# A change to a kernel

A Trainium2 kernel in raw Bass. Each change is traced through the code before it is run; then its result is given, and at the end why.

## The inputs

From the reference program:

~~~python
kernel_name = 'mk_perceiver_d1_seqx_r4_7cbc0b'
~~~

The reference program's inputs, by name, type and shape:

~~~text
x: float32 [32, 32, 256]
ctx_768: float32 [32, 257, 192]
mask_BxS2_bf1: bool [32, 257]
L0_xattn_Wq: float32 [256, 256]
L0_xattn_Wk: float32 [192, 256]
L0_xattn_Wv: float32 [192, 256]
L0_xattn_Wo: float32 [256, 256]
L0_attn_w_qkvff: float32 [1280, 256]
L0_attn_w_gated: float32 [256, 256]
L0_attn_b_gated: float32 [256]
L0_attn_w_proj: float32 [256, 256]
L0_attn_b_proj: float32 [256]
L0_attn_gn_w: float32 [256]
L0_attn_gn_b: float32 [256]
L0_attn_w_ff: float32 [256, 512]
L0_attn_rms_w: float32 [256]
L0_ffn_W1: float32 [1024, 256]
L0_ffn_b1: float32 [1024]
L0_ffn_W2: float32 [256, 1024]
L0_ffn_b2: float32 [256]
~~~

## The kernel

This version passes the check below. Parts that the changes do not touch are left out, as marked.

~~~python
from contextlib import ExitStack
import numpy as np
import concourse.bass as bass
from concourse import mybir
F32, F16, BF16, U8 = mybir.dt.float32, mybir.dt.float16, mybir.dt.bfloat16, mybir.dt.uint8
ALU = mybir.AluOpType
ACT = mybir.ActivationFunctionType
AX_X = mybir.AxisListType.X
B, S, C = 32, 32, 256
M, CC = 257, 192
H, HD = 16, 16
G, A = 4, 4
MF = 256
TB = 4
T = B // TB
P = 128
KR = CC - P
FF = 1024
BIG = 2.0 ** 126
HUGE = 3.0e38
# ... lines 21 to 37 stand in the diff
ORDER = [(step, slot) for step in JOBS for slot in JOBS[step]]
JOB_COUNT = {place: number for number, place in enumerate(ORDER)}
TERNARY = {11: (0, 0), 12: (0, 1), 13: (1, 0), 14: (1, 1)}
FIRST_STEP = {15: "XT", 16: "Q"}
def job_of(t, slot, inside):
    if not inside and (t, slot) in JOB_COUNT:
        return JOB_COUNT[t, slot], *JOBS[t][slot]
    return None
def placed(t, b, later, inside):
    tile, place = t + (b + later) // TB, (b + later) % TB
    return (tile, place) if inside or 0 <= tile < T else None
def due(plan, slot, t, inside):
    first = not inside and t == 0
    if first and FIRST_STEP.get(slot) in [name for stages in plan.values() for name, _ in stages]:
        yield FIRST_STEP[slot], 1
    for name, lag in plan.get(slot, []):
        if first and name in FIRST_STEP.values():
            continue
        if inside or 0 <= t - lag < T:
            yield name, t - lag
def run_steps(engine, step):
    for t in range(3):
        step(t)
    with engine.Fori(3, T - 1) as t:
        step(t, True)
    for t in range(T - 1, T + 3):
        step(t)
def need(engine, semaphore, value):
    if isinstance(value, int) and value <= 0:
        return
    engine.wait_ge(semaphore, value)
def apart(engine, *waits):
    waits = [w for w in waits if not (isinstance(w[1], int) and w[1] <= 0)]
    for semaphore, value in waits:
        engine.wait_ge(semaphore, value)
    if any(not isinstance(value, int) for _, value in waits):
        engine.sem_inc(PASSED[engine], 1)
def block_kernel(nc, d, out, vl_dram, mask_dram):
    with ExitStack() as ctx:
# ... lines 77 to 81 left out
        def sem(name):
            if name not in sems:
                sems[name] = ctx.enter_context(nc.semaphore(name))
            return sems[name]
# ... lines 86 to 104 left out
        w2_n = sb("w2_n", [P, 2, FF])
# ... lines 106 to 111 left out
        b1 = sb("b1", [P, 8])
# ... lines 113 to 121 left out
        w2_t = sb("w2_t", [P, 2, FF], F16)
        below = sb("below", [P, 2 * FF], F16)
        scratch = sb("scratch", [P, 2 * FF])
        w1 = sb("w1", [P, 2, FF], F16)
# ... lines 126 to 130 left out
        last_n = sb("last_n", [B, CC])
        last_t = sb("last_t", [P, 2, B])
        k_last = sb("k_last", [P, 2, B])
        v_last = sb("v_last", [B, C])
        vl = sb("vl", [P, B, 64])
        xq = sb("xq", [P, C])
        q_stats = sb("q_stats", [P, 6])
# ... lines 138 to 145 left out
        mask_u8 = sb("mask_u8", [B, M], U8)
        mask_all = sb("mask_all", [B, M], BF16)
# ... lines 148 to 173 left out
        nrm = sb("nrm", [P, 1])
# ... lines 175 to 181 left out
        gate = sb("gate", [P, 2, P])
# ... lines 183 to 198 left out
        y_rstd = sb("y_rstd", [P, TB * G])
# ... lines 200 to 210 left out
        f_hi = sb("f_hi", [P, 2, P], F16)
        f_lo = sb("f_lo", [P, 2, P], F16)
        h_g = w1_n[:, 0:4, :].rearrange("p k (i n) -> p (k i) n", i=2)
# ... lines 214 to 223 left out
        r0, r1 = p_r[:, 0:512], p_r[:, 512:1024]
# ... lines 225 to 235 left out
        def _(sp):
# ... lines 237 to 249 left out
                src = d["ctx"][bass.ds(n, 1), 0:MF, :].rearrange("o (j p) c -> p (o j) c", p=P)
                sp.dma_start(ctx_s[:, b, :, 0:CC], src).then_inc(sem(f"ctx_in{b}"), 16)
                sp.dma_start(ctx_s[:, b, :, CC:], src[:, :, P:CC]).then_inc(sem(f"ctx_in{b}"), 16)
            def load_mask(t, b):
                n = 4 * t + b
                need(sp, sem("masked"), 4 * (n - 3))
                sp.dma_start(mask_b[:, b, :], mask_dram[bass.ds(n, 1), :].broadcast_to([P, M])
                             ).then_inc(sem(f"mask_in{b}"), 16)
            def load_xq(t):
                need(sp, sem("xnq_ready"), t)
                sp.dma_start(xq[:, :], x_rows[bass.ds(t * P, P), :]).then_inc(sem("xq_in"), 16)
            load_xq(0)
            for b in range(TB):
                load_context(0, b)
            sp.wait_ge(sem("mask_ready"), 1)
            sp.dma_start(mask_dram[:, :], mask_all[:, :]).then_inc(sem("mask_out"), 16)
            sp.wait_ge(sem("mask_out"), 16)
            for b in range(TB):
                load_mask(0, b)
            sp.wait_ge(sem("v_last_ready"), 1)
            sp.dma_start(vl_dram[:, :], v_last[:, :]).then_inc(sem("vl_out"), 16)
            sp.wait_ge(sem("vl_out"), 16)
            def load_last_values(first, last):
                for a in range(A):
                    sp.dma_start(vl[32 * a:32 * a + 32, first:last, :],
                                 vl_dram[first:last, 64 * a:64 * a + 64].unsqueeze(0).broadcast_to([S, last - first, 64])
                                 ).then_inc(sem("vl_in"), 16)
            load_last_values(0, TB)
            load_xq(1)
            sp.dma_start(rms[:, :], d["rms"].rearrange("(k p) -> p k", p=P)).then_inc(sem("w_in0"), 16)
            sp.dma_start(qkvff_n[:, :, :], d["qkvff"].rearrange("(k p) n -> p k n", p=P)).then_inc(sem("w_in0"), 16)
            sp.dma_start(gated_n[:, :, :], d["gated"].rearrange("(k p) n -> p k n", p=P)).then_inc(sem("w_in1"), 16)
            sp.dma_start(w1_n[:, :, :], d["w1"].rearrange("(k p) n -> p k n", p=P)).then_inc(sem("w_in2"), 16)
            sp.dma_start(w2_n[:, :, :], d["w2"].rearrange("(k p) n -> p k n", p=P)).then_inc(sem("w_in2"), 16)
            for a in range(A):
                sp.dma_start(wo[64 * (a // 2):64 * (a // 2) + 64, a % 2, :],
                             d["wo"].rearrange("(g a e) n -> g a e n", g=G, a=A)[:, a, :, :]
                             ).then_inc(sem("wo_in"), 16)
            sp.dma_start(ff_n[:, :, :], d["wff"].rearrange("(k p) n -> p k n", p=P)).then_inc(sem("w_in3"), 16)
            for i in range(2):
                for a in range(A):
                    at = P * (a % 2) + 64 * (a // 2)
                    src = d["proj"][P * i:P * i + P, :].rearrange("p (g a e) -> p a g e", g=G, a=A)[:, a, :, :]
                    sp.dma_start(proj_n[:, i, at:at + 64].rearrange("p (g e) -> p g e", g=G), src
                                 ).then_inc(sem("w_in3"), 16)
            for name, tile in (("cos_t", cos_t), ("sin_t", sin_t)):
                sp.dma_start(tile[:, :], d[name]).then_inc(sem("tab_in"), 16)
            sp.dma_start(decay[:, :, :], d["decay"].rearrange("p (h n) -> p h n", h=2)).then_inc(sem("tab_in"), 16)
            for name, tile in (("b_proj", b_proj), ("b2", b2)):
                sp.dma_start(tile[:, :], d[name].unsqueeze(0).broadcast_to([P, C])).then_inc(sem("tab_in"), 16)
            sp.dma_start(b1[:, :], d["b1"].rearrange("(k p) -> p k", p=P)).then_inc(sem("tab_in"), 16)
            for name, tile in (("b_gate", b_gate), ("gn_w", gn_w), ("gn_b", gn_b)):
                for a in range(A):
                    sp.dma_start(tile[64 * (a // 2):64 * (a // 2) + 64, a % 2:a % 2 + 1],
                                 d[name].rearrange("(g a e) -> g a e", g=G, a=A)[:, a, :].unsqueeze(2)
                                 ).then_inc(sem("vec_in"), 16)
            load_last_values(TB, B)
            sp.sem_inc(sem("out_free"), 16)
            def step(t, inside=False):
                for b in range(TB):
                    if b == 0 and (inside or 0 < t < T - 1):
                        load_xq(t + 1)
                    if b == 0 and (inside or 0 <= t - 1 < T):
                        need(sp, sem("x1_ready"), t - 1)
                        sp.dma_start(xr[:, :], x_rows[bass.ds((t - 1) * P, P), :]).then_inc(sem("xr_in"), 16)
                    if inside or t + 1 < T:
                        load_context(t + 1, b)
                        load_mask(t + 1, b)
                    if b == 2 and (inside or 0 <= t - 3 < T):
                        sp.wait_ge(sem("y_ready"), t - 2)
                        sp.dma_start(out[bass.ds((t - 3) * P, P), :], y_out[:, :]).then_inc(sem("out_free"), 16)
            run_steps(sp, step)
            sp.wait_ge(sem("out_free"), 16 * (T + 1))
        @blk.tensor
        def _(pe):
            PASSED[pe] = sem("pe_passed")
            mm = nc.tensor.matmul
            pe.wait_ge(sem("ident_in"), 16)
            pe.wait_ge(sem("last_in"), 16)
            nc.tensor.transpose(r0[:, 0:B], last_n[:, 0:P], ident[0:B, 0:B])
            nc.tensor.transpose(r0[0:KR, B:2 * B], last_n[:, P:CC], ident[0:B, 0:B]).then_inc(sem("last_tr"), 1)
            pe.wait_ge(sem("wkv_in"), 96)
            pe.wait_ge(sem("last_t_ready"), 2)
            for m in range(2):
                mm(r1[:, B * m:B * m + B], wkv32[:, 0, P * m:P * m + P], last_t[:, 0, :], start=True, stop=False)
                mm(r1[:, B * m:B * m + B], wkv32[0:64, 1, P * m:P * m + P], last_t[0:64, 1, :], start=False, stop=True)
            mm(r1[0:B, 256:512], last_t[:, 0, :], wkv32[:, 2, :], start=True, stop=False)
            mm(r1[0:B, 256:512], last_t[0:64, 1, :], wkv32[0:64, 3, :], start=False, stop=True).then_inc(sem("last_kv"), 1)
# ... lines 338 to 347 left out
            def keys(t, b):
# ... lines 349 to 351 left out
                if isinstance(t, int) and n == 0:
                    pe.wait_ge(sem("wkv_split"), 2)
                need(pe, sem("v_lo_ready"), n)
                for m in range(2):
                    o = p_kv[:, 256 * m:256 * m + 256]
                    c = slice(P * m, P * m + P)
                    mm(o, wkv_hi[:, 0, c], c_hi[:, par, 0:2, :], start=True, stop=False)
                    mm(o, wkv_lo[:, 0, c], c_hi[:, par, 0:2, :], start=False, stop=False)
                    mm(o, wkv_hi[:, 0, c], c_lo[:, par, :, :], start=False, stop=False)
                    mm(o, wkv_hi[:, 1, c], c_hi[:, par, 2:4, :], start=False, stop=False)
                    last = mm(o, wkv_lo[0:64, 1, c], c_hi[0:64, par, 2:4, :], start=False, stop=True)
                last.then_inc(sem("k_done"), 1)
            def values(t, b):
                n, par = 4 * t + b, b % 2
                pe.wait_ge(sem("kt_ready"), n + 1)
                for j in range(2):
                    o = p_kv[:, 256 * j:256 * j + 256]
                    mm(o, c_hi[:, par, j, :], wkv_hi[:, 2, :], start=True, stop=False)
                    mm(o, c_hi[:, par, j, :], wkv_lo[:, 2, :], start=False, stop=False)
                    mm(o, c_lo[:, par, j, :], wkv_hi[:, 2, :], start=False, stop=False)
                    mm(o, c_hi[:, par, 2 + j, :], wkv_hi[:, 3, :], start=False, stop=False)
                    last = mm(o, c_hi[0:64, par, 2 + j, :], wkv_lo[0:64, 3, :], start=False, stop=True)
                last.then_inc(sem("v_done"), 1)
            def scores(t, b, g):
# ... lines 376 to 381 left out
                rows = slice(64 * half, 64 * half + 64)
                mm(p_s[half][:, 0:M], qbd[rows, m, b, :, :], k_t[rows, par, m, :],
# ... lines 384 to 397 left out
            def attend(t, b, pair):
# ... lines 399 to 405 left out
                for i in range(2):
                    g = 2 * pair + i
                    for j in range(2):
                        mm(p_o[:, P * g:P * g + P], p_hi[:, pair, 2 * i + j, :], v_s[:, b, j, g, :, :],
                           start=(j == 0), stop=False)
                        last = mm(p_o[:, P * g:P * g + 64], p_lo[:, pair, 2 * i + j, :], v_s[:, b, j, g, 0, :],
                                  start=False, stop=(j == 1))
                last.then_inc(sem("pv_done"), 1)
            def heads_transposed(o, rows):
                for b in range(TB):
                    for pair in range(2):
                        half = slice(64 * pair, 64 * pair + 64)
                        last = mm(o[half, 64 * b:64 * b + 64], rows[b], ident[:, half], start=True, stop=True)
                return last
            def OT(u):
                apart(pe, (sem("oc_ready"), 2 * u + 2), (sem("y_ready"), u - 1))
                last = heads_transposed(r1, [o_c[:, b, :] for b in range(TB)])
                last.then_inc(sem("ot_done"), 1)
            def WO(u):
                if isinstance(u, int) and u == 0:
                    pe.wait_ge(sem("wo_in"), 64)
                pe.wait_ge(sem("ot_ready"), u + 1)
                for h in range(2):
                    last = mm(r1[:, 0:C], o_t[:, h, :, :], wo[:, h, :], start=(h == 0), stop=(h == 1))
                last.then_inc(sem("wo_done"), 1)
            def T3(u):
                pe.wait_ge(sem("f_xn_ready"), u + 1)
                if isinstance(u, int) and u + 1 == T:
                    pe.wait_ge(sem("y_ready"), u)
                else:
                    pe.wait_ge(sem("x1_ready"), u + 2)
                for k in range(2):
                    last = nc.tensor.transpose(r1[:, P * k:P * k + P], f_xn[:, P * k:P * k + P], ident[:, :])
                last.then_inc(sem("t3_done"), 1)
            def XT(u):
                pe.wait_ge(sem("xnq_ready"), u + 1)
                need(pe, sem("q_t_ready"), u)
                need(pe, sem("y_ctr_ready"), u - 2)
                for k in range(2):
                    last = nc.tensor.transpose(r0[:, P * k:P * k + P], xnq[:, P * k:P * k + P], ident[:, :])
                last.then_inc(sem("xt_done"), 1)
            def Q(u):
                pe.wait_ge(sem("xq_t_ready"), u + 1)
                for m in range(2):
                    for k in range(2):
# ... lines 451 to 471 stand in the diff
                need(pe, sem("x2_ready"), u)
                if isinstance(u, int) and u == 0:
                    pe.wait_ge(sem("q_t_ready"), 3)
                for k in range(2):
                    nc.tensor.transpose(r0[:, P * k:P * k + P], xn[:, P * k:P * k + P], ident[:, :])
                for k in range(2):
                    last = nc.tensor.transpose(r0[:, 256 + P * k:256 + P * k + P], xu[:, P * k:P * k + P], ident[:, :])
                last.then_inc(sem("tr_done"), 1)
            def three(o, cols):
                for k in range(2):
                    mm(o, x_hi[:, 2 + k, :], qkvff_hi[:, k, cols], start=(k == 0), stop=False)
                    mm(o, x_hi[:, 2 + k, :], qkvff_lo[:, k, cols], start=False, stop=False)
                    last = mm(o, x_lo[:, 2 + k, :], qkvff_hi[:, k, cols], start=False, stop=(k == 1))
                return last
            def QK(u):
                pe.wait_ge(sem("x_hi_ready"), u + 1)
                pe.wait_ge(sem("x_lo_ready"), u + 1)
                need(pe, sem("f_lo_ready"), u)
                three(r1[:, :], slice(0, 2 * C)).then_inc(sem("qk_done"), 1)
            def GA(u):
                for h in range(2):
                    o = r0[:, P * h:P * h + P]
                    for k in range(2):
                        w_hi, w_lo = gated_hi[:, k, P * h:P * h + P], gated_lo[:, k, P * h:P * h + P]
                        mm(o, w_hi, x_hi[:, k, :], start=(k == 0), stop=False)
                        mm(o, w_lo, x_hi[:, k, :], start=False, stop=False)
                        last = mm(o, w_hi, x_lo[:, k, :], start=False, stop=(k == 1))
                last.then_inc(sem("g_done"), 1)
            def VR(u):
                pe.wait_ge(sem("qk_taken"), 3 * (u + 1))
                three(r1[:, 0:C], slice(2 * C, 3 * C)).then_inc(sem("vr_done"), 1)
            def O2(u):
                pe.wait_ge(sem("h_hi_ready"), u + 1)
                pe.wait_ge(sem("h_lo_ready"), u + 1)
                for f in range(8):
                    mm(r1[:, 0:C], h_hi[:, f, :], w2[:, f, :], start=(f == 0), stop=False)
                    last = mm(r1[:, 0:C], h_lo[:, f, :], w2[:, f, :], start=False, stop=(f == 7))
                last.then_inc(sem("o2_done"), 1)
            def FFN(u):
                pe.wait_ge(sem("gate_b_ready"), u + 1)
                for e in range(4):
                    o = r0[:, P * e:P * e + P]
                    c = slice(3 * C + P * e, 3 * C + P * e + P)
                    for k in range(2):
                        mm(o, qkvff_hi[:, k, c], x_hi[:, 2 + k, :], start=(k == 0), stop=False)
                        mm(o, qkvff_lo[:, k, c], x_hi[:, 2 + k, :], start=False, stop=False)
                        last = mm(o, qkvff_hi[:, k, c], x_lo[:, 2 + k, :], start=False, stop=(k == 1))
                last.then_inc(sem("ff_done"), 1)
            def T2(u):
                pe.wait_ge(sem("qk_ready"), u + 1)
                if isinstance(u, int) and u == 0:
                    pe.wait_ge(sem("vr_ready"), 1)
                need(pe, sem("h_g_ready"), 8 * u - 4)
                for i in range(4):
                    last = nc.tensor.transpose(r1[:, P * i:P * i + P], qk[:, i, :], ident[:, :])
                last.then_inc(sem("t2_done"), 1)
            def ST(u):
                apart(pe, (sem("rbd_ready"), u + 1), (sem("ff_g_ready"), u + 1), (sem("h_g_ready"), 8 * u))
                for half in range(2):
                    rows = slice(64 * half, 64 * half + 64)
                    for m in range(2):
                        for b in range(TB):
                            last = mm(p_r[32 * b:32 * b + 32, 512 * half + P * m:512 * half + P * m + P],
# ... lines 535 to 537 left out
            def Y(u):
                apart(pe, (sem("st_ready"), 2 * (u + 1)), (sem("vbd_ready"), u + 1))
                for g in range(G):
                    m, half = g // 2, g % 2
                    for a in range(A):
                        last = mm(r0[32 * a:32 * a + 32, 64 * g:64 * g + 64], st[:, half, m, 32 * a:32 * a + 32],
                                  vbd[:, g, :, 16 * a:16 * a + 16], start=True, stop=True)
                last.then_inc(sem("y_done"), 1)
            def YT(u):
                more = not isinstance(u, int) or u + 3 < T
# ... lines 548 to 550 left out
            def ACC(u):
                pe.wait_ge(sem("y_t_ready"), u + 1)
                for e in range(4):
                    mm(r0[:, 0:C], ff_g[:, e, :], wff[:, e, :], start=(e == 0), stop=False)
                for h in range(2):
                    last = mm(r0[:, 0:C], y_t[:, h, :, :], wproj[:, h, :], start=False, stop=(h == 1))
                last.then_inc(sem("acc_done"), 1)
            def weights(job, name, part):
# ... lines 559 to 576 left out
                elif name == "means":
                    pe.wait_ge(sem("abs_ready"), 2)
                    pe.wait_ge(sem("ones_ready"), 1)
                    last = mm(r0[:, 0:2], ones[:, :], abs_sum[:, :], start=True, stop=True)
                elif name == "w1":
# ... lines 582 to 587 left out
                        last = nc.tensor.transpose(o[:, P * i:P * i + P], w1_t[:, i, P * part:P * part + P],
                                                   ident16[:, :])
                elif name == "w2":
                    o = r0.bitcast(F16)
                    for f in range(4):
                        for i in range(2):
                            at, col = 256 * f + P * i, P * (4 * part + f)
                            last = nc.tensor.transpose(o[:, at:at + P], w2_t[:, i, col:col + P], ident16[:, :])
                elif name == "wff":
                    pe.wait_ge(sem("w_in3"), 16 * 9)
                    for e in range(4):
                        for i in range(2):
                            last = nc.tensor.transpose(p_r[:, 256 * e + P * i:256 * e + P * i + P],
                                                       ff_n[:, i, P * e:P * e + P], ident[:, :])
                else:
                    pe.wait_ge(sem("q_t_ready"), 3)
                    for h in range(2):
                        for i in range(2):
# ... lines 606 to 612 stand in the diff
            context_transposed(0, 0)
            keys(0, 0)
            values(0, 0)
            context_transposed(0, 1)
            def step(t, inside=False):
                for slot in range(TB * SLOTS):
                    b, part = slot // SLOTS, slot % SLOTS
                    now, before, before2, next1, next2 = (placed(t, b, k, inside) for k in (0, -1, -2, 1, 2))
                    if part == 0 and now:
                        scores(t, b, 0)
                        scores(t, b, 1)
                    if part == 0 and before2:
                        attend(*before2, 1)
                    if part == 1 and before:
                        probs_transposed(*before, 0)
                    if part == 1 and next1:
                        keys(*next1)
                    if part == 2 and now:
                        scores(t, b, 2)
                        scores(t, b, 3)
                    if part == 3 and before:
                        probs_transposed(*before, 1)
                    if part == 3 and next1:
                        values(*next1)
                    if part == 3 and before:
                        attend(*before, 0)
                    if part == 4 and next2:
# ... lines 640 to 646 stand in the diff
                    for name, u in due(PE_PLAN, slot, t, inside):
                        stages[name](u)
            run_steps(pe, step)
        @blk.scalar
        def _(act):
            def copy(o, i):
                return nc.scalar.activation(o, i, ACT.Copy)
            def context_high(t, b):
                n, par = 4 * t + b, b % 2
                act.wait_ge(sem("ct_done"), n + 1)
                need(act, sem("v_done"), n - 1)
                copy(c_hi[:, par, :, :], p_ct[:, :].rearrange("p (j n) -> p j n", j=4)).then_inc(sem("hi_done"), 1)
            def keys_out(t, b):
                n, par = 4 * t + b, b % 2
                act.wait_ge(sem("k_done"), n + 1)
                need(act, sem("s_done"), 4 * (n - 1))
                copy(k_t[:, par, :, 0:MF], p_kv[:, :].rearrange("p (m n) -> p m n", m=2)).then_inc(sem("kt_ready"), 1)
            def exps(t, b, g):
# ... lines 665 to 671 left out
                nc.scalar.activation(prob[:, par, g, :], sm[:, g, :], ACT.Exp, bias=neg_max[:, g:g + 1], scale=-1.0,
# ... lines 673 to 676 left out
                need(act, sem("pv_done"), 2 * n - 1 + pair)
                copy(p_hi[:, pair, :, :], p_pt[:, :].rearrange("p (j n) -> p j n", j=4)
                     ).then_inc(sem(f"p_hi{pair}_ready"), 1)
            def values_high(t, b):
                n = 4 * t + b
                act.wait_ge(sem("v_done"), n + 1)
                need(act, sem("pv_done"), 2 * (n - 3))
                copy(v_s[:, b, :, :, 0, :], p_kv[:, :].rearrange("p (j g n) -> p j g n", j=2, g=G)
                     ).then_inc(sem("v_hi_ready"), 1)
            def XT(u):
                act.wait_ge(sem("xt_done"), u + 1)
                need(act, sem("q_done"), u)
                copy(xq_t[:, :, :], r0[:, 0:C].rearrange("p (k n) -> p k n", k=2)).then_inc(sem("xq_t_ready"), 1)
            def Q(u):
                act.wait_ge(sem("q_done"), u + 1)
                need(act, sem("qbd_ready"), 4 * u)
                copy(q_t[:, :, :], r0[:, 0:C].rearrange("p (k n) -> p k n", k=2)).then_inc(sem("q_t_ready"), 1)
            def T3(u):
# ... lines 695 to 709 stand in the diff
                nc.scalar.activation(squares[:, :], xn[:, :], ACT.Square,
                                     accum_out=sum_sq[:, :]).then_inc(sem("ss_ready"), 1)
            def TR(u):
                act.wait_ge(sem("tr_done"), u + 1)
                need(act, sem("ff_done"), u)
                copy(x_hi[:, :, :], r0[:, :].rearrange("p (k n) -> p k n", k=4)).then_inc(sem("x_hi_ready"), 1)
            def GA(u):
                act.wait_ge(sem("gate_b_ready"), u + 1)
                need(act, sem("gate_ready"), u)
                nc.scalar.activation(gate_th[:, :, :], gate_b[:, :, :], ACT.Tanh,
                                     scale=0.5).then_inc(sem("gate_th_ready"), 1)
            def VR(u):
                act.wait_ge(sem("vr_done"), u + 1)
                need(act, sem("vbd_ready"), u)
                copy(vr[:, :], r1[:, 0:C]).then_inc(sem("vr_ready"), 1)
            def FFN(u):
                act.wait_ge(sem("ff_done"), u + 1)
                need(act, sem("acc_done"), u)
                nc.scalar.activation(ff_g[:, :, :], r0[:, :].rearrange("p (k n) -> p k n", k=4),
                                     ACT.Gelu).then_inc(sem("ff_g_ready"), 1)
            def T2(u):
# ... lines 731 to 733 left out
                copy(qk_t[:, :, :], r1[:, :].rearrange("p (k n) -> p k n", k=4)).then_inc(sem("qk_t_ready"), 1)
            def y_squares(u):
# ... lines 736 to 738 left out
            def weights(job, name, part):
# ... lines 740 to 750 left out
                    last = copy(wff[:, 0:2, :], r0[:, :].rearrange("p (k n) -> p k n", k=2))
                elif name == "proj":
                    last = copy(wproj[:, 0, :], r0[:, 0:C])
                elif name == "w1":
                    last = copy(w1[:, part, 0:512], r0.bitcast(F16)[:, 0:512])
                elif name == "w2":
                    last = copy(w2[:, 4 * part:4 * part + 2, :],
                                r0.bitcast(F16)[:, 0:512].rearrange("p (k n) -> p k n", k=2))
                else:
                    act.sem_inc(sem("job_hi"), 1)
                    return
                last.then_inc(sem("job_hi"), 1)
            act.wait_ge(sem("wkv_in"), 96)
            copy(wkv_hi[:, :, :], wkv32[:, :, :]).then_inc(sem("wkv_split"), 1)
            act.wait_ge(sem("v_last_ready"), 1)
            copy(k_last[:, :, :], r1[:, 0:2 * B].rearrange("p (m n) -> p m n", m=2)).then_inc(sem("k_last_ready"), 1)
            XT(0)
            Q(0)
            context_high(0, 0)
# ... lines 770 to 776 stand in the diff
                    b, part = slot // SLOTS, slot % SLOTS
                    now, before, next1, next2 = (placed(t, b, k, inside) for k in (0, -1, 1, 2))
                    if part == 1 and before:
                        probs_high(*before, 0)
                    if part == 1 and now:
                        exps(t, b, 0)
                        exps(t, b, 1)
                    if part == 2 and next1:
                        keys_out(*next1)
                    if part == 3 and before:
                        probs_high(*before, 1)
                    if part == 3 and now:
                        exps(t, b, 2)
                        exps(t, b, 3)
                    if part == 4 and next1:
                        values_high(*next1)
                    if part == 4 and next2:
                        context_high(*next2)
                    if not inside and t == 0 and slot == 9:
# ... lines 796 to 801 left out
                    if job_of(t, slot, inside):
                        weights(*job_of(t, slot, inside))
                    for name, u in due(ACT_PLAN, slot, t, inside):
                        stages[name](u)
            run_steps(act, step)
        @blk.vector
        def _(dve):
# ... lines 809 to 836 left out
            def output_taken(t, b):
# ... lines 838 to 844 left out
                for a in range(A):
                    rows = slice(32 * a, 32 * a + 32)
# ... lines 847 to 853 left out
            def q_stats_(u):
                dve.wait_ge(sem("xq_in"), 16 * (u + 1))
                statistics(u, xq, q_stats, q_mv, sem("q_stats_ready"), sem("q_mv_ready"), sem("xnq_ready"))
            def q_norm(u):
# ... lines 858 to 861 left out
            def OT(u):
                dve.wait_ge(sem("ot_done"), u + 1)
                need(dve, sem("wo_done"), u)
                v.tensor_copy(o_t[:, :, :, :], r1[:, 0:C].rearrange("p (b h r) -> p h b r", b=TB, h=2)
                              ).then_inc(sem("ot_ready"), 1)
            def WO(u):
# ... lines 868 to 870 left out
                v.tensor_tensor(x1[:, :], r1[:, 0:C], xr[:, :], ALU.add).then_inc(sem("x1_ready"), 1)
                dve.wait_ge(sem("x1_ready"), u + 1)
                statistics(u, x1, stats, mv, sem("stats_ready"), sem("mv_ready"), sem("xn_ready"))
            def T3(u):
                dve.wait_ge(sem("f_hi_ready"), u + 1)
                need(dve, sem("h_done"), 2 * u)
                v.tensor_tensor(f_lo[:, :, :], r1[:, 0:C].rearrange("p (k n) -> p k n", k=2), f_hi[:, :, :],
                                ALU.subtract).then_inc(sem("f_lo_ready"), 1)
            def norm(u):
# ... lines 880 to 884 left out
            def rms_norm(u):
                dve.wait_ge(sem("nrm_ready"), u + 1)
                v.tensor_scalar(nrm_c[:, :], nrm[:, :], C ** -0.5, 1e-8, ALU.mult, ALU.max
# ... lines 888 to 892 left out
            def H1(u):
                dve.wait_ge(sem("h_g_ready"), 8 * (u + 1))
                need(dve, sem("o2_done"), u)
                v.tensor_copy(h_hi[:, :, :], h_g[:, :, :]).then_inc(sem("h_hi_ready"), 1)
            def TR(u):
# ... lines 898 to 901 left out
            def GA(u):
# ... lines 903 to 906 left out
            def QK(u):
                dve.wait_ge(sem("qk_done"), u + 1)
                need(dve, sem("qk_ready"), u)
                v.tensor_tensor(qk_cos[:, :], r1[:, :], cos_t[:, :], ALU.mult).then_inc(sem("qk_taken"), 1)
                v.tensor_tensor(qk_sin[:, 0::2], r1[:, 1::2], sin_t[:, 0::2], ALU.mult).then_inc(sem("qk_taken"), 1)
                v.tensor_tensor(qk_sin[:, 1::2], r1[:, 0::2], sin_t[:, 1::2], ALU.mult).then_inc(sem("qk_taken"), 1)
            def gate_out(u):
# ... lines 914 to 916 left out
                v.scalar_tensor_tensor(out=gate[:, :, :], in0=gate_th[:, :, :], scalar=1.0, in1=gate_b[:, :, :],
                                       op0=ALU.add, op1=ALU.mult).then_inc(sem("gate_ready"), 1)
            def O2(u):
# ... lines 920 to 922 left out
                v.tensor_tensor(y_out[:, :], r1[:, 0:C], x2b[:, :], ALU.add).then_inc(sem("y_ready"), 1)
            def ST(u):
# ... lines 925 to 930 left out
            def Y(u):
# ... lines 932 to 940 left out
            def y_variance(u):
# ... lines 942 to 944 left out
            def y_norm(u):
                dve.wait_ge(sem("y_rstd_ready"), u + 1)
                need(dve, sem("yt_done"), u)
                v.tensor_tensor(y_n[:, :, :, :].rearrange("p b g n -> p g b n"),
                                y_ctr[:, :, :].rearrange("p (g b) n -> p g b n", g=G),
                                y_rstd[:, :].rearrange("p (g b) -> p g b", g=G).unsqueeze(3).broadcast_to([P, G, TB, HD]),
                                ALU.mult
                                ).then_inc(sem("y_n_ready"), 1)
            def YT(u):
# ... lines 954 to 964 left out
            def ACC(u):
# ... lines 966 to 971 left out
            def ffn_norm(u):
# ... lines 973 to 976 left out
            def ternary(i, half):
                w, tern, n = ((w1_n, w1_t, 4), (w2_n, w2_t, 1))[i]
                blocks = slice(n * half, n * half + n)
                cols = slice(FF * half, FF * half + FF)
# ... lines 981 to 987 left out
            def weights(job, name, part):
                dve.wait_ge(sem("job_done"), job + 1)
                dve.wait_ge(sem("job_hi"), job + 1)
                if name == "qkvff":
                    k, lot = part // 3, part % 3
                    w = 512 if lot < 2 else 256
                    cols = slice(512 * lot, 512 * lot + w)
# ... lines 995 to 1001 left out
                elif name == "wff":
                    last = v.tensor_copy(wff[:, 2:4, :], r1[:, :].rearrange("p (k n) -> p k n", k=2))
                elif name == "proj":
                    last = v.tensor_copy(wproj[:, 1, :], r0[:, C:2 * C])
                elif name == "w1":
                    last = v.tensor_copy(w1[:, part, 512:1024], r0.bitcast(F16)[:, 512:1024])
# ... lines 1008 to 1010 left out
                else:
                    v.tensor_scalar(mean_abs[:, :], r0[:, 0:2], 1.0 / (FF * C), 1e-8, ALU.mult, ALU.max
# ... lines 1013 to 1021 left out
            v.tensor_copy(last_t[:, 0, :], r0[:, 0:B]).then_inc(sem("last_t_ready"), 1)
            v.tensor_copy(last_t[0:64, 1, :], r0[0:64, B:2 * B]).then_inc(sem("last_t_ready"), 1)
# ... lines 1024 to 1027 left out
            q_norm(0)
            dve.wait_ge(sem("last_kv"), 1)
            for a in range(A):
                last = v.tensor_copy(v_last[:, 64 * a:64 * a + 64].rearrange("p (g n) -> p g n", g=G),
                                     r1[0:B, 256:512].rearrange("p (g a n) -> p a g n", g=G, a=A)[:, a, :, :])
# ... lines 1033 to 1037 left out
            stages = {"OT": OT, "WO": WO, "T3": T3, "norm": norm, "rms_norm": rms_norm, "H": H1, "T": TR, "G": GA,
                      "QK": QK, "gate": gate_out, "O2": O2, "q_stats": q_stats_, "q_norm": q_norm, "ST": ST, "Y": Y,
                      "y_variance": y_variance, "y_norm": y_norm, "YT": YT, "ACC": ACC, "ffn_norm": ffn_norm}
            def step(t, inside=False):
                for slot in range(TB * SLOTS):
                    b, part = slot // SLOTS, slot % SLOTS
                    now, before, before2, next1 = (placed(t, b, k, inside) for k in (0, -1, -2, 1))
# ... lines 1045 to 1060 left out
                    if job_of(t, slot, inside):
                        weights(*job_of(t, slot, inside))
                    if not inside and t == 0 and slot in TERNARY:
                        ternary(*TERNARY[slot])
                    for name, u in due(DVE_PLAN, slot, t, inside):
                        stages[name](u)
            run_steps(dve, step)
        @blk.gpsimd
        def _(pool):
# ... lines 1070 to 1109 left out
            def norm(u):
                rstd_of(u, mv, var_eps, rstd, sem("mv_ready"), sem("xn_ready"), sem("var_eps_ready"), sem("rstd_ready"))
            def nrm_(u):
                pool.wait_ge(sem("ss_ready"), u + 1)
                need(pool, sem("nrm_c_ready"), u)
                g_.tensor_tensor(nrm[:, :], sum_sq[:, :], halves[:, 1, 0:1], ALU.pow).then_inc(sem("nrm_ready"), 1)
            def low_hidden(u):
                pool.wait_ge(sem("h_hi_ready"), u + 1)
                need(pool, sem("o2_done"), u)
                g_.tensor_tensor(h_lo[:, :, :], h_g[:, :, :], h_hi[:, :, :], ALU.subtract
                                 ).then_inc(sem("h_lo_ready"), 1)
            def q_norm(u):
                rstd_of(u, q_mv, q_ve, q_rstd, sem("q_mv_ready"), sem("xnq_ready"), sem("q_ve_ready"), sem("q_rstd_ready"))
            def residual(u):
# ... lines 1124 to 1140 left out
            def gates(u):
                pool.wait_ge(sem("gate_ready"), u + 1)
                need(pool, sem("y_t_ready"), u)
                g_.tensor_tensor(gate_w[:, :, :], gate[:, :, :], ax(gn_w2[:, :], P), ALU.mult
                                 ).then_inc(sem("gate_w_ready"), 1)
                g_.tensor_tensor(gate_o[:, :, :], gate[:, :, :], ax(gn_b2[:, :], P), ALU.mult
                                 ).then_inc(sem("gate_o_ready"), 1)
            def r_queries(u):
# ... lines 1149 to 1156 left out
            def y_rstd_(u):
# ... lines 1158 to 1160 left out
                g_.tensor_tensor(y_rstd[:, :], y_ve[:, :], halves[:, 0, :], ALU.pow).then_inc(sem("y_rstd_ready"), 1)
            def ffn_norm(u):
                rstd_of(u, f_mv, f_ve, f_rstd, sem("f_mv_ready"), sem("f_xn_ready"), sem("f_ve_ready"), sem("f_rstd_ready"))
            def out_bias(u):
                pool.wait_ge(sem("x2_ready"), u + 1)
                need(pool, sem("y_ready"), u)
                g_.tensor_tensor(x2b[:, :], x2[:, :], b2[:, :], ALU.add).then_inc(sem("x2b_ready"), 1)
            g_.memset(halves[:, 0, :], -0.5).then_inc(sem("halves_ready"), 1)
            g_.memset(halves[:, 1, :], 0.5).then_inc(sem("halves_ready"), 1)
            g_.memset(ones[:, :], 1.0).then_inc(sem("ones_ready"), 1)
            pool.wait_ge(sem("halves_ready"), 2)
            pool.wait_ge(sem("mask_u8_in"), 16)
            g_.tensor_scalar(mask_all[:, :], mask_u8[:, :], 1.0, BIG, ALU.subtract, ALU.mult
                             ).then_inc(sem("mask_ready"), 1)
            q_norm(0)
            pool.wait_ge(sem("k_last_ready"), 1)
            last_key(0, 0)
            pool.wait_ge(sem("masks_in"), 32)
            for b in range(TB):
                queries(0, b)
# ... lines 1181 to 1187 stand in the diff
                    now, next1 = placed(t, b, 0, inside), placed(t, b, 1, inside)
                    pair = placed(t, b, -2, inside) if b % 2 == 1 else None
                    if part == 1 and pair:
                        output_scaled(*pair)
                    if part == 2 and next1:
                        last_key(*next1)
                    if part == 4 and now:
                        if not inside and b == 0 and t < 2:
                            pool.wait_ge(sem("vl_in"), 64 * (t + 1))
                        last_value(t, b)
                    if inside or t + 1 < T:
                        first = not inside and t == 0
                        for place in (range(TB) if slot == 18 else []) if first else queries_at.get(slot, []):
                            queries(t + 1, place)
                    if not inside and t == 0 and slot == 15:
                        pool.wait_ge(sem("vec_in"), 16 * 3 * A)
                        g_.tensor_scalar(gn_w2[:, :], gn_w[:, :], 0.5, None, ALU.mult).then_inc(sem("gn_ready"), 1)
                        g_.tensor_scalar(gn_b2[:, :], gn_b[:, :], 0.5, None, ALU.mult).then_inc(sem("gn_ready"), 1)
                        pool.wait_ge(sem("gn_ready"), 2)
                    for name, u in due(POOL_PLAN, slot, t, inside):
                        stages[name](u)
            run_steps(pool, step)
def tables():
    f = np.float32
    p = np.arange(P)
    t = {"ident": np.eye(P, dtype=f)}
    t["head_mask"] = ((p[:, None] % 64) // HD == np.arange(A)[None, :]).astype(f)
    t["batch_mask"] = (p[:, None] // S == np.arange(TB)[None, :]).astype(f)
    half = C // 2
    pos = np.arange(S, dtype=f)
# ... lines 1218 to 1225 left out
    gamma = f(1.0) - f(2.0) ** (f(-5.0) - np.arange(H, dtype=f))
# ... lines 1227 to 1231 left out
def kernel(**inputs):
# ... lines 1233 to 1235 left out
    names = {"x": "x", "ctx": "ctx_768", "mask": "mask_BxS2_bf1", "wq": "L0_xattn_Wq", "wk": "L0_xattn_Wk",
# ... lines 1237 to 1239 left out
             "w1": "L0_ffn_W1", "b1": "L0_ffn_b1", "w2": "L0_ffn_W2", "b2": "L0_ffn_b2"}
    host = {k: np.ascontiguousarray(inputs[v]) for k, v in names.items()}
    host["x"] = host["x"].reshape(B * S, C)
# ... lines 1243 to 1248 left out
    out = nc.dram_tensor("out", (B * S, C), F32, kind="ExternalOutput").ap()
    vl_dram = nc.dram_tensor("vl_dram", (B, C), F32, kind="Internal").ap()
    mask_dram = nc.dram_tensor("mask_dram", (B, M), BF16, kind="Internal").ap()
    block_kernel(nc, d, out, vl_dram, mask_dram)
    r = run(nc, [arrays], core_ids=[0])
    return r.results[0]["out"].reshape(B, S, C)
~~~

## The check

Each version is built for the chip and then run in the instruction-level simulator with its race detector on. The run must end, and the outputs must be finite and agree with the reference within bounds. A version can fail by a data race, a semaphore race, a deadlock, NaN or inf, wrong values, a read of memory that it has not written, or a refusal by the build. The simulator fills memory that was never written with NaN and refuses most reads of bytes that still belong to an earlier tile.

## Change 1, to the kernel above

~~~diff
--- before.py
+++ after.py
@@ -21,17 +21,18 @@
 EPS = 1e-5
 SLOTS = 5
 PASSED = {}
-PE_PLAN = {2: [("ST", 2)], 3: [("Y", 2)], 5: [("XT", -1), ("O2", 3)], 6: [("Q", -1)], 8: [("YT", 2), ("OT", 1)],
-           9: [("WO", 1)], 10: [("ACC", 2)], 12: [("T3", 2)], 13: [("T", 1)], 14: [("QK", 1)], 15: [("G", 1)],
-           16: [("VR", 1)], 17: [("FF", 1)], 18: [("H", 2)], 19: [("T2", 1)]}
-ACT_PLAN = {4: [("y_squares", 2)], 5: [("XT", -1)], 6: [("Q", -1)], 11: [("squares_sum", 1)], 12: [("T3", 2)],
-            13: [("T", 1)], 16: [("G", 1), ("VR", 1)], 18: [("FF", 1), ("H", 2)], 19: [("T2", 1)]}
-DVE_PLAN = {0: [("H", 3)], 2: [("ST", 2)], 3: [("q_stats", -1), ("Y", 2)], 4: [("q_norm", -1)],
-            5: [("y_variance", 2), ("O2", 3)], 7: [("y_norm", 2)], 8: [("YT", 2), ("OT", 1)], 9: [("WO", 1)],
-            10: [("ACC", 2), ("norm", 1)], 11: [("ffn_norm", 2)], 12: [("rms_norm", 1), ("T3", 2)],
-            13: [("T", 1)], 14: [("QK", 1)], 15: [("G", 1)], 17: [("gate", 1)]}
-POOL_PLAN = {0: [("r_queries", 2)], 1: [("low_hidden", 3)], 3: [("q_norm", -1)], 5: [("y_rstd", 2)],
-             9: [("norm", 1)], 10: [("ffn_norm", 2)], 11: [("nrm", 1)], 12: [("out_bias", 2), ("residual", 1)],
+PE_PLAN = {0: [("T2", 2)], 3: [("ST", 2)], 4: [("Y", 2)], 5: [("O2", 3)], 6: [("XT", -1)], 7: [("Q", -1)],
+           8: [("OT", 1)], 9: [("WO", 1), ("YT", 2)], 11: [("ACC", 2)], 12: [("T", 1)], 13: [("T3", 2)],
+           14: [("QK", 1)], 15: [("G", 1)], 16: [("VR", 1)], 17: [("FF", 1)], 18: [("Ha", 2)], 19: [("Hb", 2)]}
+ACT_PLAN = {0: [("T2", 2)], 5: [("y_squares", 2)], 6: [("XT", -1)], 7: [("Q", -1)], 10: [("squares_sum", 1)],
+            12: [("T", 1)], 13: [("T3", 2)], 16: [("G", 1), ("VR", 1)], 18: [("FF", 1), ("Ha", 2)],
+            19: [("Hb", 2)]}
+DVE_PLAN = {0: [("H", 3)], 3: [("ST", 2)], 4: [("q_stats", -1), ("Y", 2)], 5: [("q_norm", -1), ("y_variance", 2)],
+            6: [("O2", 3)], 7: [("y_norm", 2)], 8: [("OT", 1)], 9: [("WO", 1), ("YT", 2)], 10: [("norm", 1)],
+            11: [("ACC", 2), ("rms_norm", 1)], 12: [("T", 1), ("ffn_norm", 2)], 13: [("T3", 2)],
+            14: [("QK", 1)], 15: [("G", 1)], 17: [("gate", 1)]}
+POOL_PLAN = {1: [("r_queries", 2)], 2: [("low_hidden", 3)], 4: [("q_norm", -1)], 5: [("y_rstd", 2)],
+             9: [("norm", 1)], 11: [("nrm", 1), ("ffn_norm", 2)], 12: [("out_bias", 2), ("residual", 1)],
              15: [("qk_sum", 1)], 17: [("gates", 1)], 18: [("v_blocks", 1)]}
 JOBS = {0: {3 + i: ("qkvff", i) for i in range(6)} | {9: ("gated", 0), 10: ("means", 0)},
         1: {0: ("w1", 0), 1: ("w1", 1), 2: ("w2", 0), 3: ("w2", 1), 4: ("wff", 0), 10: ("proj", 0)}}
@@ -451,21 +452,23 @@
                         last = mm(r0[:, P * m:P * m + P], wq[:, k, P * m:P * m + P], xq_t[:, k, :],
                                   start=(k == 0), stop=(k == 1))
                 last.then_inc(sem("q_done"), 1)
-            def H1(u):
+            def hidden(u, bank, first):
+                for m in range(4):
+                    o, c = bank[:, P * m:P * m + P], slice(P * (first + m), P * (first + m) + P)
+                    for k in range(2):
+                        mm(o, w1[:, k, c], f_hi[:, k, :], start=(k == 0), stop=False)
+                        last = mm(o, w1[:, k, c], f_lo[:, k, :], start=False, stop=(k == 1))
+                last.then_inc(sem("h_done"), 1)
+            def Ha(u):
                 pe.wait_ge(sem("f_hi_ready"), u + 1)
                 pe.wait_ge(sem("f_lo_ready"), u + 1)
-                another = not (isinstance(u, int) and u + 1 == T)
-                if another:
+                if not (isinstance(u, int) and u + 1 == T):
                     pe.wait_ge(sem("vr_ready"), u + 2)
-                for m in range(8):
-                    if m == 4 and another:
-                        pe.wait_ge(sem("ff_g_ready"), u + 2)
-                    o = (r1 if m < 4 else r0)[:, P * (m % 4):P * (m % 4) + P]
-                    for k in range(2):
-                        mm(o, w1[:, k, P * m:P * m + P], f_hi[:, k, :], start=(k == 0), stop=False)
-                        last = mm(o, w1[:, k, P * m:P * m + P], f_lo[:, k, :], start=False, stop=(k == 1))
-                    if m % 4 == 3:
-                        last.then_inc(sem("h_done"), 1)
+                hidden(u, r1, 0)
+            def Hb(u):
+                if not (isinstance(u, int) and u + 1 == T):
+                    pe.wait_ge(sem("ff_g_ready"), u + 2)
+                hidden(u, r0, 4)
             def TR(u):
                 pe.wait_ge(sem("xn_ready"), u + 1)
                 pe.wait_ge(sem("xu_ready"), u + 1)
@@ -606,7 +609,7 @@
                             last = nc.tensor.transpose(r0[:, 256 * h + P * i:256 * h + P * i + P],
                                                        proj_n[:, i, P * h:P * h + P], ident[:, :])
                 last.then_inc(sem("job_done"), 1)
-            stages = {"OT": OT, "WO": WO, "T3": T3, "XT": XT, "Q": Q, "T": TR, "G": GA, "QK": QK, "VR": VR, "H": H1,
+            stages = {"OT": OT, "WO": WO, "T3": T3, "XT": XT, "Q": Q, "T": TR, "G": GA, "QK": QK, "VR": VR, "Ha": Ha, "Hb": Hb,
                       "O2": O2, "FF": FFN, "T2": T2, "ST": ST, "Y": Y, "YT": YT, "ACC": ACC}
             XT(0)
             Q(0)
@@ -640,7 +643,7 @@
                         context_transposed(*next2)
                     if job_of(t, slot, inside):
                         weights(*job_of(t, slot, inside))
-                    if not inside and (t, slot) in ((0, 15), (1, 5), (1, 13)):
+                    if not inside and (t, slot) in ((0, 15), (1, 6), (1, 12)):
                         jobs = 1 + max(JOB_COUNT[t, s] for s in JOBS[t] if s < slot)
                         pe.wait_ge(sem("job_hi"), jobs)
                         pe.wait_ge(sem("job_lo"), jobs)
@@ -695,15 +698,17 @@
                 act.wait_ge(sem("t3_done"), u + 1)
                 need(act, sem("h_done"), 2 * u)
                 copy(f_hi[:, :, :], r1[:, 0:C].rearrange("p (k n) -> p k n", k=2)).then_inc(sem("f_hi_ready"), 1)
-            def H1(u):
+            def hidden(u, bank, first):
+                act.wait_ge(sem("h_done"), 2 * u + 1 + first // 4)
+                for m in range(4):
+                    nc.scalar.activation(h_g[:, first + m, :], bank[:, P * m:P * m + P], ACT.Gelu,
+                                         bias=b1[:, first + m:first + m + 1]).then_inc(sem("h_g_ready"), 1)
+            def Ha(u):
                 need(act, sem("h_hi_ready"), u)
                 need(act, sem("h_lo_ready"), u)
-                for m in range(8):
-                    if m % 4 == 0:
-                        act.wait_ge(sem("h_done"), 2 * u + 1 + m // 4)
-                    bank = r1 if m < 4 else r0
-                    nc.scalar.activation(h_g[:, m, :], bank[:, P * (m % 4):P * (m % 4) + P], ACT.Gelu,
-                                         bias=b1[:, m:m + 1]).then_inc(sem("h_g_ready"), 1)
+                hidden(u, r1, 0)
+            def Hb(u):
+                hidden(u, r0, 4)
             def squares_sum(u):
                 act.wait_ge(sem("xn_ready"), u + 1)
                 need(act, sem("nrm_ready"), u)
@@ -770,7 +775,7 @@
             keys_out(0, 0)
             values_high(0, 0)
             context_high(0, 1)
-            stages = {"T3": T3, "XT": XT, "squares_sum": squares_sum, "Q": Q, "H": H1, "T": TR, "G": GA, "VR": VR,
+            stages = {"T3": T3, "XT": XT, "squares_sum": squares_sum, "Q": Q, "Ha": Ha, "Hb": Hb, "T": TR, "G": GA, "VR": VR,
                       "FF": FFN, "T2": T2, "y_squares": y_squares}
             def step(t, inside=False):
                 for slot in range(TB * SLOTS):
@@ -1181,7 +1186,7 @@
             stages = {"norm": norm, "nrm": nrm_, "low_hidden": low_hidden, "q_norm": q_norm, "residual": residual,
                       "qk_sum": qk_sum, "v_blocks": v_blocks, "gates": gates, "r_queries": r_queries,
                       "y_rstd": y_rstd_, "ffn_norm": ffn_norm, "out_bias": out_bias}
-            queries_at = {8: [0, 1], 13: [2], 18: [3]}
+            queries_at = {9: [0, 1], 13: [2], 18: [3]}
             def step(t, inside=False):
                 for slot in range(TB * SLOTS):
                     b, part = slot // SLOTS, slot % SLOTS
~~~

### Trace

1. Hunks in order.
   - Plans: T2 moves from slot 19 lag 1 to slot 0 lag 2. ST, Y, XT, Q, YT, ACC and T3 move one slot later, T moves from 13 to 12, and H splits into Ha (18) and Hb (19). O2 now precedes XT, OT and WO precede YT, and T precedes T3. The other engines' tables move alike.
   - PE: H1 becomes `hidden`, Ha (r1) and Hb (r0).
   - PE stage names change.
   - Job guards move from (1,5) and (1,13) to (1,6) and (1,12).
   - ACT: H1 splits the same way, with new stage names.
   - Pool: queries 0 and 1 move from slot 8 to slot 9.

2. Names. Plans use "Ha" and "Hb" for PE and ACT, and both dictionaries hold them. DVE keeps "H" with `"H": H1`, its own function. No lookup is missing.

3. Counts in the split. PE `hidden` adds one h_done per call, so two per tile. ACT waits `2 * u + 1 + first // 4`: for tile 0 that is 1 (first=0) and 2 (first=4); for tile 3, 7 and 8; for tile 7, 15 and 16. h_g_ready rises by 4 in each half, 8 per tile, as before. Columns 128*(first+m) cover 0..1023 and b1 columns 0..7. Values are unchanged.

4. r1 over the step boundary. Ha(t-2) writes r1 at slot 18 after `vr_ready` u+2 = t, meaning VR(t-1) was taken. T2 then comes at slot 0 of the next step. T2(0) is at step 2: `need` gets -4 and is skipped, and `vr_ready` 1 covers VR(0). T2(1) at step 3 waits for h_g_ready 4, Ha(0)'s four Gelus. T2(7) at step 9 waits for 52 = 8*6+4, Ha(6). VR(u) is covered since Ha(u-1) waited vr_ready u+1. Both the Gelu and VR reads of r1 are ordered.

5. T2 to ST. Could ST(t-2) at slot 3 overwrite r1 before ACT has copied T2? ST waits rbd_ready u+1, whose producer r_queries runs at Pool slot 1; its waits are left out, so the chain through qk_t_ready is not visible. This dependency has the same tile number before and after, and PE's T2, then ST order is kept. ST's h_g_ready 8u is Hb(t-3), issued at slot 19 of the previous step, so r0 is read too.

6. r1 in the middle of a step. Y (slot 4) waits st_ready 2(u+1), and O2 (slot 5) follows on PE, so ST's r1 half has been read. O2 also waits h_hi_ready and h_lo_ready of t-3, from DVE slot 0 and Pool slot 2. OT at slot 8 waits y_ready u-1 = t-2, the DVE O2 of t-3 at slot 6. WO waits ot_ready. T3 (13) waits x1_ready u+2 = t, WO(t-1); at step 9 it waits y_ready 7, O2(6). QK (14) waits f_lo_ready t-1, T3(t-2), and f_lo itself follows f_hi_ready. At step 10 O2(7) follows Ha(7) through h_hi_ready 8.

7. r0. XT(t+1) at 6 waits y_ctr_ready t-1, which is Y(t-2). Q waits xq_t_ready. YT now comes at 9, after Q at 7. Its body is left out; `more = ... u + 3 < T` is the case where tile t+1 exists. YT still follows Q, so a wait for that tile's Q points backwards. ACC waits y_t_ready. T at 12 waits x2_ready u = t-1, ACC(t-2), so putting it before T3 opens nothing on r0. GA has no wait of its own but follows QK's x_hi_ready and x_lo_ready waits. FF waits gate_b_ready. Hb waits ff_g_ready u+2 = t. For u=7, Ha's f_hi_ready follows T3(7), which required f_xn_ready 8 and so the ACC readout.

8. Job guards. Step 1 has jobs at 0..4 and 10. The first plan stage on PE in step 1 is XT(2) at slot 6; O2 has lag 3 and gives nothing at 5. The guard at 6 runs before `due`, with jobs up to wff. OT(0) and WO(0) at 8 and 9 use r1 after it. proj at 10 waits q_t_ready 3, which is Q(2). The next stage is T(0) at 12, guarded at 12, since ACC and T3 have no tile yet. In step 0, XT(1) and Q(1) remain at 15 and 16 through FIRST_STEP, with guard (0,15).

9. Can the new orders cycle? Slots 10 to 13:
   - DVE norm 10 gives xn_ready; ACT squares_sum 10; Pool nrm 11.
   - Pool ffn_norm 11 needs f_mv_ready, presumably from DVE ACC 11, which needs PE ACC 11 and so DVE YT 9.
   - DVE rms_norm 11 comes after ACC and waits nrm_ready, and Pool issues nrm before ffn_norm.
   - PE T 12 needs xn, xu and x2, nothing from DVE slot 12 on the printed lines. DVE T, then ffn_norm, gives PE T3 13.

   If Pool did ffn_norm before nrm, it would still wait only on DVE ACC. No edge points forward.

10. Slots 3 to 9. DVE q_stats 4 precedes DVE Y 4, and Pool q_norm 4 follows last_value at that slot. DVE q_norm comes at 5. The same pattern serves norm (Pool 9 after last_value, DVE 10). At t=0 last_value waits vl_in 64, which SP issues without needing xnq. ACT y_squares 5 needs DVE Y 4, y_variance 5 follows, Pool y_rstd 5, DVE y_norm 7, PE YT 9. DVE WO precedes YT at 9, as on PE, so x1 statistics do not wait for YT.

11. Slots 18, 19, 0. ACT FF, then Ha: Ha needs h_hi_ready and h_lo_ready ≥ t-2, from DVE slot 0 and Pool slot 2 of this step. PE Hb waits for ACT FF 18, which precedes ACT Ha and needs ff_done of PE 17 and acc_done of PE 11. DVE H at slot 0 waits 8(u+1) = 8(t-2), from Hb(t-3) at ACT 19. PE and ACT T2 at 0 need Ha only. Closed.

12. Buffers. h_g: ACT Ha waits for both readers, and Hb follows in ACT's FIFO. f_hi waits h_done 2u, both halves. x_hi waits ff_done u = t-1, FF(t-2). ff_g waits acc_done u. q_t waits qbd_ready 4u. Pool queries at 9 still follow ACT Q at 7, and precede next-step scores at slot 0. SP asks y_ready at b=2 and xnq_ready from the previous step, both satisfiable. The qk, qk_t and rbd protection lines are left out, but their counts are tied to tiles, and T2(t-2) at slot 0 precedes the next qk_sum at 15.

13. Weighing. No wait points forward on a queue, every printed bank reuse has its count, and both loop ends fit T=8. The riskiest new access is T2's write of r1 one step boundary later; it is closed by `need(pe, sem("h_g_ready"), 8 * u - 4)` together with Ha's vr_ready wait. The remaining doubt lies in the left-out waits of YT, r_queries and the ACT T2. The forecast is a pass.

Verdict before the run: it passes the check (chance of passing: 84 in 100).

### Result

The version failed with a semaphore race.

~~~text
SemaphoreRace: SP (I-125) increments semaphore 122:vl_in from 64 to 80 and is not ordered after Pool (I-5403)'s wait for it >= 64, which can be met by SP (I-83) (incremented it to 16), SP (I-84) (incremented it to 32), SP (I-85) (incremented it to 48), SP (I-86) (incremented it to 64) and also by SP (I-84) (incremented it to 32), SP (I-85) (incremented it to 48), SP (I-86) (incremented it to 64) and this update: on hardware the wait may pass after either.
~~~

## Trying a fix

The message names SP's increment of vl_in from 64 to 80 (I-125) and Pool's wait for 64 (I-5403). I-83 to I-86 are the four DMAs of `load_last_values(0, TB)`. Counting SP's instructions onward, I-125 is the first DMA of `load_last_values(TB, B)`. Between them SP waits only for xnq_ready 1, so three early increments plus I-125's can also make 64. The change moved Pool's q_norm(1) from slot 3 to slot 4, behind `last_value`. Pool therefore reaches the vl_in wait without first waiting for q_mv_ready 2. The repair can order the second load after the increments Pool counts. A wait by SP itself does so, keeps the new plan and needs no further semaphore. No other printed shared DMA count shows this slip.

~~~diff
--- before.py
+++ after.py
@@ -305,4 +305,5 @@
                                  d[name].rearrange("(g a e) -> g a e", g=G, a=A)[:, a, :].unsqueeze(2)
                                  ).then_inc(sem("vec_in"), 16)
+            sp.wait_ge(sem("vl_in"), 64)
             load_last_values(TB, B)
             sp.sem_inc(sem("out_free"), 16)
~~~

All four early increments now precede SP's wait for 64, and I-125 and the three DMAs behind it follow that wait, so none can stand in for an early one. Pool's second threshold stays 128. The wait depends only on DMAs already issued, so it cannot close a cycle. The remaining risk is another fault of the large reordering, in waits left out around YT, r_queries or the ACT T2, which this early stop hid. Chance of passing: 80 in 100.

The patched version passed the check.

The pass confirms that the added wait orders the second `vl` batch; the patched version was not run on a chip. This cures the fault and keeps the change whole. It gives up an overlap: SP holds back the second batch and all its later work until the first has landed. A separate semaphore for that batch would avoid the hold. "q_mv_ready 2" rests partly on the left-out body of `rstd_of`.

## Why change 1 failed

For a wait for at least a count, an increment that the wait did not count and that can stand in for one that it counted must be ordered after the wait or after the increments that it counted. This is a settled property of the check, and the message reports a case with neither order.

A chip is exposed too. The Trainium skill's DMA page says a DMA's 16 increments come from engines that finish independently, and that two DMAs in flight on one semaphore can fill each other's count. No chip run shows this here.

Before the change Pool ran q_norm(1) at slot 3, ahead of the wait. Through q_mv_ready 2 and xq_in 32 that stage depended on `load_xq(1)`, which SP issues after the first batch. No printed line ordered SP's second batch after that wait or after the first batch's increments. No run shown settles why the earlier version passed.

The trace in hindsight. Step 10 went wrong. It says "At t=0 last_value waits vl_in 64, which SP issues without needing xnq". It asked only whether the wait can be met, not which increments can meet it. It had also noticed that "Pool q_norm 4 follows last_value at that slot", but drew only a deadlock check from it.

Step 13 then limited its weighing to forward waits and bank reuse, and named T2's write of r1 as the riskiest access. The unchanged SP preamble, whose consumer's timing had moved, was never examined for semaphore sharing. That the patched version passes with the whole reordering in place agrees with the counts in steps 3, 4 and 8, which also hold on recount.

To carry over. When a plan change moves a stage across a wait on a DMA semaphore, list every increment of that semaphore and check that those beyond the threshold that can stand in for a counted one are ordered after the wait or after the increments that it counts. Two DMA batches sharing one semaphore can need this, where a wait asks for less than their total, even where their lines are unchanged.
